# A change to a kernel

A Trainium2 kernel in Tile. Each change is traced through the code before it is run; then its result is given, and at the end why.

## The inputs

From the reference program:

~~~python
kernel_name = 'mk_conv_seq_d2_conv_nhwc128_c3e75e'
~~~

The reference program's inputs, by name, type and shape:

~~~text
x: float32 [8, 128, 128, 128]
L0_conv_w_qkv: float32 [128, 384]
L0_conv_w_out: float32 [128, 128]
L0_conv_b_out: float32 [128]
L0_conv_gamma: float32 [128]
L0_conv_beta: float32 [128]
L1_conv_Win: float32 [128, 512]
L1_conv_conv_w: float32 [256, 1, 3, 3]
L1_conv_conv_b: float32 [256]
L1_conv_Wxproj: float32 [256, 10]
L1_conv_dt_weight: float32 [4, 256, 8]
L1_conv_A_log: float32 [1024, 1]
L1_conv_D_param: float32 [1024]
L1_conv_dt_bias: float32 [1024]
L1_conv_gamma: float32 [256]
L1_conv_beta: float32 [256]
L1_conv_Wout: float32 [256, 128]
~~~

## The kernel

This version passes the check below. Parts that the changes do not touch are left out, as marked.

~~~python
from contextlib import ExitStack, contextmanager
import concourse.bass as bass
import concourse.tile as tile
from concourse import mybir
from concourse.masks import make_identity
from concourse._compat import with_exitstack
F32 = mybir.dt.float32
BF16 = mybir.dt.bfloat16
AF = mybir.ActivationFunctionType
ALU = mybir.AluOpType
AX = mybir.AxisListType
PSUM = bass.MemoryType.PSUM
DRAM = bass.MemoryType.DRAM
P = 128
B = 8
H = W = 128
L = H * W
NH, HD = 4, 32
NC2 = 2
R = 8
K = 4
GW = 4
GN = GW * H
NG = W // GW
CH = 1024
CW = CH // H
NCH = L // CH
EPS0 = 1e-3
EPS1 = 1e-5
NAT, TURN = 0, 1
def split3(nc, parts, x):
    for j in range(3):
        nc.vector.tensor_copy(parts[j], x)
        if j < 2:
            nc.vector.tensor_tensor(x, x, parts[j], ALU.subtract)
def pipeline(n, stages):
    for t in range(n + max(lag for lag, _ in stages)):
        for lag, stage in stages:
            if 0 <= t - lag < n:
                stage(t - lag)
def deepest_first(*stages):
    return [(i, s) for i, s in reversed(list(enumerate(stages)))]
@contextmanager
def in_order(tc):
    bb = tc.nc.cur_bb
    first = len(bb.bb.instructions)
    yield
    assert tc.nc.cur_bb is bb
    info = mybir.DependencyInfo(mybir.DependencyClass.NoSync, mybir.DependencyReason.DATA)
    last = {}
    for i in bb.bb.instructions[first:]:
        if i.engine in last:
            tc.add_manual_dep(i, last[i.engine].name, info, reason="in_order")
        last[i.engine] = i
@with_exitstack
def layer0(ctx: ExitStack, tc, xT, w_qkv, w_out, b_out, gamma, beta, win, x1, zs):
    nc = tc.nc
    const = ctx.enter_context(tc.tile_pool(name="l0c", bufs=1))
    xp = ctx.enter_context(tc.tile_pool(name="l0x", bufs=2))
    wp = ctx.enter_context(tc.tile_pool(name="l0w", bufs=3))
    sm = ctx.enter_context(tc.tile_pool(name="l0s", bufs=4))
    ps = ctx.enter_context(tc.tile_pool(name="l0p", bufs=7, space=PSUM))
    psc = ctx.enter_context(tc.tile_pool(name="l0pc", bufs=1, space=PSUM))
    ident = const.tile([P, P], F32, name="ident")
    make_identity(nc, ident)
    ones = const.tile([P, P], F32, name="ones")
    nc.vector.memset(ones, 1.0)
    half = const.tile([P, GW], F32, name="half")
    nc.vector.memset(half, -0.5)
    wq = const.tile([P, 3 * P], F32, name="wq")
    nc.sync.dma_start(wq, w_qkv)
    wz = const.tile([P, NC2 * P], F32, name="wz")
    nc.sync.dma_start(wz, win[:, NC2 * P :])
    wo = const.tile([P, P], F32, name="wo")
    nc.sync.dma_start(wo, w_out)
    bb = const.tile([P, GW, P], F32, name="bb")
    for i in range(GW):
        nc.sync.dma_start(bb[:, i, :], b_out.to_broadcast([P, P]))
    gb = const.tile([P, 2], F32, name="gb")
    nc.sync.dma_start(gb[:, 0:1], gamma)
    nc.sync.dma_start(gb[:, 1:2], beta)
    mean = const.tile([P, 2], F32, name="mean")
# ... lines 83 to 88 left out
    for i in range(3):
        vt = const.tile([P, GW, P + 1], F32, name=f"vt{i}")
        nc.vector.memset(vt[:, :, P : P + 1], 1.0)
        vts.append(vt)
    for i in range(2):
        cn = const.tile([P, P], F32, name=f"ctxn{i}")
        nc.vector.memset(cn, 0.0)
        ctxs.append(cn)
    def load(b):
        x = xp.tile([P, W, H], F32, name="x")
        for i in range(8):
            s = slice(16 * i, 16 * i + 16)
            nc.sync.dma_start(x[:, s, :], xT[b, :, s, :])
        return x
    def gate(b, x, g):
        v = x.rearrange("p w h -> p h w") if b % K >= 2 else x
        z = wp.tile([P, NC2, GW, P], F32, name="z", bufs=2)
        for c in range(NC2):
            pz = ps.tile([P, GW, P], F32, name="pz", tag="ps")
            nc.tensor.matmul(
                pz, wz[:, c * P : c * P + P], v[:, g * GW : (g + 1) * GW, :], start=True, stop=True
            )
            nc.scalar.activation(z[:, c], pz, AF.Silu)
        dst = zs[b].rearrange("c p l -> p c l")[:, :, g * GN : g * GN + GN]
        nc.sync.dma_start(dst, z.rearrange("p c w h -> p c (w h)"))
    def row_max(x, gate_of):
        mx = sm.tile([P, NG], F32, name="mx", bufs=2)
        for g in range(NG):
            pk = ps.tile([P, GW, P], F32, name="pk", tag="ps")
            for i in range(GW):
                nc.tensor.matmul(pk[:, i, :], x[:, g * GW + i, :], wq[:, P : 2 * P], start=True, stop=True)
            nc.vector.tensor_reduce(mx[:, g : g + 1], pk, AX.XY, ALU.max)
            if gate_of:
                gate(*gate_of, g)
        m = sm.tile([P, 1], F32, name="m")
        nc.vector.tensor_reduce(m, mx, AX.X, ALU.max)
        dg = sm.tile([P, P], F32, name="dg", bufs=2)
        nc.vector.tensor_scalar(dg, ident, m, None, ALU.mult)
        pm = ps.tile([P, P], F32, name="pm", tag="ps")
        nc.tensor.matmul(pm, ones, dg, start=True, stop=True)
        mb = sm.tile([P, 1, P], F32, name="mb", bufs=2)
        nc.scalar.copy(mb[:, 0, :], pm)
        return mb
    def context(b, x, mb):
        pc = psc.tile([P, P + 1], F32, name="pc")
        eks = {}
        def project(g):
            xg = x[:, g * GW : (g + 1) * GW, :]
            pk = ps.tile([P, GW, P], F32, name="pkT", tag="ps")
            nc.tensor.matmul(pk, wq[:, P : 2 * P], xg, start=True, stop=True)
            pv = ps.tile([P, GW, P], F32, name="pvT", tag="ps")
            nc.tensor.matmul(pv, wq[:, 2 * P : 3 * P], xg, start=True, stop=True)
            eks[g] = ek = wp.tile([P, GW, P], F32, name="ek")
            nc.vector.tensor_tensor(ek, pk, mb.to_broadcast([P, GW, P]), ALU.subtract)
            nc.scalar.copy(vts[g % 3][:, :, 0:P], pv)
            nc.scalar.activation(ek, ek, AF.Exp)
        def add(g):
            ek = eks.pop(g)
            for i in range(GW):
                nc.tensor.matmul(
                    pc, ek[:, i, :], vts[g % 3][:, i, :],
                    start=(g == 0 and i == 0), stop=(g == NG - 1 and i == GW - 1),
                )
        pipeline(NG, deepest_first(project, add))
        rs = sm.tile([P, 1], F32, name="rs")
        nc.vector.reciprocal(rs, pc[:, P : P + 1])
        cn = ctxs[b % 2]
        for h in range(NH):
            s = slice(HD * h, HD * h + HD)
            nc.vector.tensor_scalar(cn[s, s], pc[s, s], rs[s, :], HD**-0.5, ALU.mult, ALU.mult)
        return cn
    def attend(b, x, cn):
        qs, gs, os, vs = {}, {}, {}, {}
        def query(g):
            pq = ps.tile([P, GW * NH, HD], F32, name="pq", tag="ps")
            nc.tensor.matmul(pq, wq[:, 0:P], x[:, g * GW : (g + 1) * GW, :], start=True, stop=True)
            qm = sm.tile([P, GW * NH, 1], F32, name="qm")
            nc.vector.tensor_reduce(qm, pq, AX.X, ALU.max)
            qs[g] = q = wp.tile([P, GW * NH, HD], F32, name="q", bufs=4)
            nc.vector.tensor_tensor(q, pq, qm.to_broadcast([P, GW * NH, HD]), ALU.subtract)
            nc.scalar.activation(q, q, AF.Exp)
        def normalize(g):
            q = qs[g]
            t = sm.tile([P, GW * NH, 1], F32, name="qs")
            nc.vector.tensor_reduce(t, q, AX.X, ALU.add)
            nc.vector.reciprocal(t, t)
            nc.gpsimd.tensor_tensor(q, q, t.to_broadcast([P, GW * NH, HD]), ALU.mult)
        def through_wo(g):
            q = qs.pop(g).rearrange("p (w n) d -> p w (n d)", w=GW)
            pg = ps.tile([P, GW, P], F32, name="pg", tag="ps")
            for i in range(GW):
                nc.tensor.matmul(pg[:, i, :], q[:, i, :], wo, start=True, stop=True)
            gs[g] = gt = wp.tile([P, GW, P], F32, name="gt")
            nc.scalar.copy(gt, pg)
        def through_context(g):
            po = ps.tile([P, GW, P], F32, name="po", tag="ps")
            nc.tensor.matmul(po, cn, gs.pop(g), start=True, stop=True)
            os[g] = o = wp.tile([P, GW, P], F32, name="o", bufs=5)
            nc.vector.tensor_tensor(o, po, bb, ALU.add)
            vs[g] = sq = wp.tile([P, GW, P], F32, name="sq")
            nc.scalar.activation(sq, o, AF.Square)
        def variance(g):
            var = sm.tile([P, GW], F32, name="var")
            nc.vector.tensor_reduce(var, vs[g], AX.X, ALU.add)
            nc.gpsimd.tensor_scalar(var, var, 1.0 / P, EPS0, ALU.mult, ALU.add)
            vs[g] = rstd = sm.tile([P, GW, 1], F32, name="rstd")
            nc.gpsimd.tensor_tensor(rstd[:, :, 0], var, half, ALU.pow)
        def scale(g):
            o = os[g]
            nc.vector.tensor_tensor(o, o, vs.pop(g).to_broadcast([P, GW, P]), ALU.mult)
        def finish(g):
            o = os.pop(g)
            pt = ps.tile([P, GW, P], F32, name="pt", tag="ps")
            for i in range(GW):
                nc.tensor.transpose(pt[:, i, :], o[:, i, :], ident)
            y = wp.tile([P, GW, P], F32, name="x1t")
            nc.scalar.activation(y, pt, AF.Identity, bias=gb[:, 1:2], scale=gb[:, 0:1])
            xg = x[:, g * GW : (g + 1) * GW, :]
            nc.gpsimd.tensor_tensor(xg, y, xg, ALU.add)
            if g % 2 == 1:
                t = x[:, (g - 1) * GW : (g + 1) * GW, :].rearrange("p w h -> p (w h)")
                nc.sync.dma_start(x1[b][:, (g - 1) * GN : (g + 1) * GN], t)
        pipeline(
            NG,
            deepest_first(query, normalize, through_wo, through_context, variance, scale, finish),
        )
    x, before = load(0), None
    for b in range(B):
        mb = row_max(x, before)
        nxt = load(b + 1) if b + 1 < B else None
        cn = context(b, x, mb)
        attend(b, x, cn)
        x, before = nxt, (b, x)
    for g in range(NG):
        gate(*before, g)
@with_exitstack
def layer1_front(ctx: ExitStack, tc, x1, win, conv_w, conv_b, wxp, d_par, ubs, xds, xps, gs):
    nc = tc.nc
    const = ctx.enter_context(tc.tile_pool(name="l1c", bufs=1))
    big = ctx.enter_context(tc.tile_pool(name="l1b", bufs=1))
    io = ctx.enter_context(tc.tile_pool(name="l1i", bufs=2))
    wp = ctx.enter_context(tc.tile_pool(name="l1w", bufs=6))
    ps = ctx.enter_context(tc.tile_pool(name="l1p", bufs=4, space=PSUM))
    ident = const.tile([P, P], F32, name="ident1")
    make_identity(nc, ident)
    bsel = const.tile([P, P], F32, name="bsel")
    nc.vector.tensor_copy(bsel, ident[:, R : R + 1].to_broadcast([P, P]))
    one3 = const.tile([3, P], BF16, name="one3")
    nc.vector.memset(one3, 1.0)
    wi = const.tile([P, 4 * P], F32, name="wi")
    nc.sync.dma_start(wi, win)
    cw = const.tile([P, NC2, 9], F32, name="cw")
    nc.sync.dma_start(cw, conv_w.rearrange("(c p) t -> p c t", p=P))
    cb = const.tile([P, NC2], F32, name="cb")
    nc.sync.dma_start(cb, conv_b.rearrange("(c p) o -> p (c o)", p=P))
    wx = const.tile([P, NC2, R + 2], F32, name="wx")
    nc.sync.dma_start(wx, wxp.rearrange("(c p) r -> p c r", p=P))
    sd = const.tile([P, K, NC2], F32, name="sd")
    nc.sync.dma_start(sd, d_par.rearrange("(k c p) o -> p k (c o)", p=P, c=NC2))
    xbs, xdt = [], []
    for i in range(2):
        xb = const.tile([P, NC2, CW + 2, H + 2], F32, name=f"xb{i}")
        nc.gpsimd.memset(xb, 0.0)
        xbs.append(xb)
        xd = const.tile([P, CH], F32, name=f"xd{i}")
        nc.gpsimd.memset(xd, 0.0)
        xdt.append(xd)
    ures = big.tile([P, NC2, L], F32, name="ures")
    uturn = ures.rearrange("p c (w h) -> p c h w", h=H)
    def natural(b):
        x1s, xd, accs = {}, {}, {}
        def load(g):
            x1s[g] = t = io.tile([P, CH], F32, name="x1t", bufs=1)
            nc.sync.dma_start(t, x1[b][:, g * CH : g * CH + CH])
        def project(g):
            x = x1s.pop(g)
            xb = xbs[g % 2]
            for c in range(NC2):
                px = ps.tile([P, CW, H], F32, name="pxb", tag="ps")
                for hf in range(2):
                    nc.tensor.matmul(
                        px[:, hf * 4 : hf * 4 + 4, :], wi[:, c * P : c * P + P],
                        x[:, hf * 512 : hf * 512 + 512], start=True, stop=True,
                    )
                nc.scalar.copy(xb[:, c, 1 : CW + 1, 1 : H + 1], px)
            inner = slice(1, H + 1)
            if g == 0:
                nc.gpsimd.memset(xb[:, :, 0, :], 0.0)
            else:
                old = xbs[(g - 1) % 2]
                nc.scalar.copy(old[:, :, CW + 1, inner], xb[:, :, 1, inner])
                nc.scalar.copy(xb[:, :, 0, inner], old[:, :, CW, inner])
            if g == NCH - 1:
                nc.gpsimd.memset(xb[:, :, CW + 1, :], 0.0)
        def at(g, c, dw, dh):
            return xbs[g % 2][:, c, 1 + dw : 1 + dw + CW, 1 + dh : 1 + dh + H]
        def conv_back(g):
            accs[g] = []
            for c in range(NC2):
                acc = wp.tile([P, CW, H], F32, name="acc", tag="w")
                nc.scalar.activation(acc, at(g, c, 0, 0), AF.Copy, scale=cw[:, c, 4:5])
                for dh in (-1, 0, 1):
                    t = 3 * (dh + 1)
                    tap = io.tile([P, CW, H], F32, name="tap", bufs=3)
                    nc.scalar.activation(tap, at(g, c, -1, dh), AF.Copy, scale=cw[:, c, t : t + 1])
                    nc.gpsimd.tensor_tensor(acc, acc, tap, ALU.add)
                accs[g].append(acc)
        def conv_next(g):
            for c, acc in enumerate(accs[g]):
                for dw, dh in ((0, -1), (0, 1), (1, -1), (1, 0), (1, 1)):
                    t = 3 * (dh + 1) + dw + 1
                    nc.vector.scalar_tensor_tensor(
                        acc, at(g, c, dw, dh), cw[:, c, t : t + 1], acc, ALU.mult, ALU.add
                    )
        def finish(g):
            for c, acc in enumerate(accs.pop(g)):
                u = ures[:, c, g * CH : g * CH + CH]
                nc.scalar.activation(u, acc.rearrange("p w h -> p (w h)"), AF.Silu, bias=cb[:, c : c + 1])
        def by_rows(g):
            px = ps.tile([P, CH], F32, name="px", tag="ps")
            for hf in range(2):
                s = slice(hf * 512, hf * 512 + 512)
                for c in range(NC2):
                    u = ures[:, c, g * CH + hf * 512 : g * CH + hf * 512 + 512]
                    nc.tensor.matmul(px[0 : R + 2, s], wx[:, c, :], u, start=(c == 0), stop=(c == NC2 - 1))
            xd[g] = t = xdt[g % 2]
            nc.scalar.copy(t[0 : R + 2, :], px[0 : R + 2, :])
            nc.sync.dma_start(xds[b][:, g * CH : g * CH + CH], t[0 : R + 2, :])
        def by_b(g):
            t = xd.pop(g)
            pb = ps.tile([P, CH], F32, name="pb", tag="ps")
            for hf in range(2):
                s = slice(hf * 512, hf * 512 + 512)
                nc.tensor.matmul(pb[:, s], bsel, t[:, s], start=True, stop=True)
            for c in range(NC2):
                ub = wp.tile([P, CH], F32, name="ub", tag="w")
                nc.vector.tensor_tensor(ub, ures[:, c, g * CH : g * CH + CH], pb, ALU.mult)
                nc.sync.dma_start(ubs[b, NAT, c][:, g * CH : g * CH + CH], ub)
        pipeline(
            NCH,
            [
                (0, load), (2, conv_back), (3, finish), (5, by_b),
                (1, project), (4, by_rows), (2, conv_next),
            ],
        )
    def split(b):
        half = (R + 2) // 2
        for i in range(2):
            r = slice(i * half, i * half + half)
            x = wp.tile([P, half, H], F32, name="xw", tag="w")
            nc.sync.dma_start(x, xds[b].rearrange("r (w h) -> w r h", h=H)[:, r, :])
            pt = ps.tile([P, half, P], F32, name="ptx", tag="ps")
            for j in range(half):
                nc.tensor.transpose(pt[:, j, :], x[:, j, :], ident)
            y = wp.tile([P, half, W], F32, name="xh", tag="w")
            nc.scalar.copy(y, pt)
            for order, v in ((TURN, y), (NAT, x)):
                q = io.tile([P, 3, half, P], BF16, name="parts", tag="tap", bufs=3)
                split3(nc, [q[:, j] for j in range(3)], v)
                dst = xps[b, order].rearrange("j r (a e) -> a j r e", e=P)
                for j in range(3):
                    nc.sync.dma_start(dst[:, j, r, :], q[:, j])
    def turned(b):
        g, s = b % 2, b // 2
        def uf(c, i):
            m = NCH - 1 - i if s % 2 == 1 else i
            if s >= 2:
                v = uturn[:, c, m * CW : m * CW + CW, :]
            else:
                v = ures[:, c, m * CH : m * CH + CH].rearrange("p (a b) -> p a b", b=H)
            return v[:, ::-1, ::-1] if s % 2 == 1 else v
        def sums(i):
            for c in range(NC2):
                t = wp.tile([P, CW, H], F32, name="g", tag="w")
                d = sd[:, s, c : c + 1]
                dst = gs[g, c][:, i * CH : i * CH + CH].rearrange("p (a b) -> p a b", b=H)
                if s == 0:
                    nc.scalar.activation(t, uf(c, i), AF.Copy, scale=d)
                else:
                    nc.sync.dma_start(t, dst)
                    nc.vector.scalar_tensor_tensor(t, uf(c, i), d, t, ALU.mult, ALU.add)
                nc.sync.dma_start(dst, t)
        def by_b(i):
            br = io.tile([3, CH], BF16, name="br", tag="z")
            nc.sync.dma_start(br, xps[b, TURN, :, R, i * CH : i * CH + CH])
            pb = ps.tile([P, CW, W], F32, name="pbt", tag="ps")
            for hf in range(2):
                nc.tensor.matmul(
                    pb[:, hf * 4 : hf * 4 + 4, :], one3, br[:, hf * 512 : hf * 512 + 512],
                    start=True, stop=True,
                )
            for c in range(NC2):
                ub = wp.tile([P, CW, W], F32, name="ubt", tag="w")
                nc.vector.tensor_tensor(ub, uturn[:, c, i * CW : i * CW + CW, :], pb, ALU.mult)
                nc.sync.dma_start(ubs[b, TURN, c][:, i * CH : i * CH + CH], ub.rearrange("p h w -> p (h w)"))
        split(b)
        for i in range(NCH):
            sums(i)
        for i in range(NCH):
            by_b(i)
    for b in range(B):
        natural(b)
        turned(b)
@with_exitstack
def layer1_scan(ctx: ExitStack, tc, ubs, xps, zs, gs, dtw, dtb, a_log, gamma, beta, w_out, out):
    nc = tc.nc
    const = ctx.enter_context(tc.tile_pool(name="l2c", bufs=1))
    big = ctx.enter_context(tc.tile_pool(name="l2b", bufs=1))
    wp = ctx.enter_context(tc.tile_pool(name="l2w", bufs=3))
    sm = ctx.enter_context(tc.tile_pool(name="l2s", bufs=4))
    px = ctx.enter_context(tc.tile_pool(name="l2px", bufs=3, space=PSUM))
    pe = ctx.enter_context(tc.tile_pool(name="l2pe", bufs=1, space=PSUM))
    dram = ctx.enter_context(tc.tile_pool(name="l2d", bufs=1, space=DRAM))
    tc.strict_bb_all_engine_barrier()
    sa = const.tile([P, K, NC2], F32, name="sa")
    nc.sync.dma_start(sa, a_log.rearrange("(k c p) o -> p k (c o)", p=P, c=NC2))
    nc.scalar.activation(sa, sa, AF.Exp)
    nc.vector.tensor_scalar(sa, sa, -1.0, None, ALU.mult)
    D2 = 2 * P
    wparts = dram.tile([3, R, K, D2], BF16, name="wparts")
    bparts = dram.tile([3, K, D2], BF16, name="bparts")
    for dst, src, rows in ((wparts, dtw.rearrange("k r d -> r k d"), R), (bparts, dtb.rearrange("o (k d) -> o k d", d=D2), 1)):
        x = wp.tile([rows, K, D2], F32, name="w32", tag="sp", bufs=3)
        nc.sync.dma_start(x, src)
        q = wp.tile([rows, 3, K, D2], BF16, name="w16", tag="ub", bufs=4)
        split3(nc, [q[:, j] for j in range(3)], x)
        for j in range(3):
            if rows == 1:
                nc.sync.dma_start(dst[j : j + 1], q[:, j])
            else:
                nc.sync.dma_start(dst[j], q[:, j])
    NR = R + 2
    half = const.tile([P, GW, 2], F32, name="half2")
    nc.vector.memset(half, -0.5)
    rws, dws = [], []
    for i in range(3):
        t = const.tile([P, CH], BF16, name=f"rows{i}")
        nc.gpsimd.memset(t, 0.0)
        nc.gpsimd.memset(t[64:96, :], 1.0)
        rws.append(t)
    for i in range(2):
        t = const.tile([P, D2], BF16, name=f"dtw{i}")
        nc.gpsimd.memset(t, 0.0)
        dws.append(t)
    csel = const.tile([P, P], BF16, name="csel")
    nc.gpsimd.memset(csel, 0.0)
    nc.gpsimd.memset(csel[96:99, :], 1.0)
    wg = const.tile([P, NC2, P], F32, name="wg")
    nc.sync.dma_start(wg, w_out.rearrange("(c p) m -> p c m", p=P))
    gb = const.tile([P, 2, NC2], F32, name="gb2")
    nc.sync.dma_start(gb[:, 0, :], gamma.rearrange("(c p) o -> p (c o)", p=P))
    nc.sync.dma_start(gb[:, 1, :], beta.rearrange("(c p) o -> p (c o)", p=P))
    means = wp.tile([P, P], F32, name="means", tag="r", bufs=2)
    nc.vector.memset(means, 1.0 / (NC2 * P))
    mean = const.tile([P, 32], F32, name="mean2")
    nc.vector.memset(mean, 0.0)
    nc.vector.memset(mean[:, 0:1], 1.0 / (NC2 * P))
    sel = const.tile([P, NC2, 2], F32, name="sel")
    nc.vector.memset(sel, 0.0)
    for j in range(2):
        for hf in range(2):
            at = 32 * (2 * j + hf)
            nc.vector.memset(sel[at : at + 1, hf, j : j + 1], 1.0)
    pb = pe.tile([P, P], F32, name="pbw", tag="pt")
    for c in range(NC2):
        bt = wp.tile([P, P], F32, name="bt", tag="z", bufs=5)
        nc.vector.tensor_copy(bt, gb[:, 1, c : c + 1].to_broadcast([P, P]))
        nc.tensor.matmul(pb, bt, wg[:, c, :], start=(c == 0), stop=(c == NC2 - 1))
    bw = const.tile([P, P], F32, name="bw")
    nc.vector.tensor_copy(bw, pb)
    for c in range(NC2):
        nc.vector.tensor_scalar(wg[:, c, :], wg[:, c, :], gb[:, 0, c : c + 1], None, ALU.mult)
    pb = pe.tile([P, P], F32, name="pbm", tag="pt")
    for c in range(NC2):
        nc.tensor.matmul(pb, means, wg[:, c, :], start=(c == 0), stop=(c == NC2 - 1))
    for c in range(NC2):
        nc.vector.tensor_tensor(wg[:, c, :], wg[:, c, :], pb, ALU.subtract)
    y = big.tile([P, NC2, L], F32, name="y")
    yturn = y.rearrange("p c (w h) -> p c h w", h=H)
    class Slot:
        def __init__(self, n, o, s):
            self.o, self.s = o, s
            self.b, self.k = o // 4 + 2 * s, o % 4
            self.back = self.k % 2 == 1
            self.order = NAT if self.k >= 2 else TURN
            self.dt_image, dt_dir = 2 * self.k + self.b // 4, self.b % 4
            self.dt_order = NAT if dt_dir >= 2 else TURN
            self.dt_turned_back = self.back != (dt_dir % 2 == 1)
            self.y_turned = (self.order == TURN) != (s >= 2)
            self.y_back = s % 2 == 1
            self.dw = dws[n % 2]
        def weights(self):
            w = self.dw
            for i in range(3):
                for j in range(3):
                    at = NR * (3 * j + i)
                    nc.sync.dma_start(w[at : at + R, :], wparts[j, :, self.k, :])
            nc.sync.dma_start(w[9 * NR : 9 * NR + 3, :], bparts[:, self.s, :])
        def at(self, i):
            return NCH - 1 - i if self.back else i
        def y_at(self, i, hf):
            m = 2 * self.at(i) + hf
            if self.y_back:
                m = 2 * NCH - 1 - m
            if self.y_turned:
                v = yturn[:, :, m * GW : m * GW + GW, :]
            else:
                v = y[:, :, m * GN : m * GN + GN].rearrange("p c (a b) -> p c a b", b=H)
            return v[:, :, ::-1, ::-1] if self.y_back else v
    units = []
    for o in range(B):
        for s in ([3, 0, 1, 2] if o % 4 < 2 else [1, 2, 3, 0]):
            sl = Slot(len(units) // NCH, o, s)
            units += [(sl, i) for i in range(NCH)]
    ubt, sp, da, st = {}, {}, {}, {}
    def fill_y(o, m):
        nc.sync.dma_start(y[:, :, m * CH : m * CH + CH], gs[o // 4].rearrange("c p l -> p c l")[:, :, m * CH : m * CH + CH])
    def load_rows(n):
        sl, i = units[n]
        m = sl.at(i)
        if i == 0:
            sl.weights()
        rw = rws[n % 3]
        md = NCH - 1 - m if sl.dt_turned_back else m
        src = xps[sl.dt_image, sl.dt_order].rearrange("j r l -> (j r) l")
        for j in range(3):
            nc.sync.dma_start(rw[3 * NR * j : 3 * NR * j + 3 * NR, :], src[:, md * CH : md * CH + CH])
        nc.sync.dma_start(rw[96:99, :], xps[sl.b, sl.order, :, R + 1, m * CH : m * CH + CH])
    def load(n):
        sl, i = units[n]
        m = sl.at(i)
        ubt[n] = wp.tile([P, NC2, CH], F32, name="ubt", tag="ub", bufs=4)
        nc.sync.dma_start(ubt[n], ubs[sl.b, sl.order].rearrange("c p l -> p c l")[:, :, m * CH : m * CH + CH])
    def delta(n, c):
        sl, i = units[n]
        rw = rws[n % 3]
        da[n, c] = p = px.tile([P, CH], F32, name="px")
        for hf in range(2):
            if sl.dt_turned_back:
                src = rw[:, (1 - hf) * 512 : (1 - hf) * 512 + 512][:, ::-1]
            else:
                src = rw[:, hf * 512 : hf * 512 + 512]
            nc.tensor.matmul(p[:, hf * 512 : hf * 512 + 512], sl.dw[:, c * P : c * P + P], src, start=True, stop=True)
    def soften(n, c):
        sp[n, c] = t = wp.tile([P, CH], F32, name="sp", tag="sp", bufs=3)
        nc.scalar.activation(t, da[n, c], AF.Softplus)
    def decay(n, c):
        sl, i = units[n]
        nc.scalar.activation(da[n, c], sp[n, c], AF.Exp, scale=sa[:, sl.s, c : c + 1])
    def weigh(n, c):
        nc.gpsimd.tensor_tensor(ubt[n][:, c, :], ubt[n][:, c, :], sp.pop((n, c)), ALU.mult)
    def scan(n, c):
        sl, i = units[n]
        x, e = da[n, c], ubt[n][:, c, :]
        start = 0.0 if i == 0 else st[n - 1][:, c : c + 1]
        if sl.back:
            nc.vector.tensor_tensor_scan(e[:, ::-1], x[:, ::-1], e[:, ::-1], start, ALU.mult, ALU.add)
        else:
            nc.vector.tensor_tensor_scan(e, x, e, start, ALU.mult, ALU.add)
    def state(n):
        sl, i = units[n]
        st.pop(n - 1, None)
        if i < NCH - 1:
            st[n] = t = sm.tile([P, NC2], F32, name="state")
            at = 0 if sl.back else CH - 1
            nc.vector.tensor_reduce(t, ubt[n][:, :, at : at + 1], AX.X, ALU.max)
    cps, ts = {}, {}
    def spread(n, hf, tag):
        cps[n, hf] = p = pe.tile([P, 1, GN], F32, name="pc", tag=tag)
        nc.tensor.matmul(p[:, 0, :], csel, rws[n % 3][:, hf * 512 : hf * 512 + 512], start=True, stop=True)
# ... lines 559 to 572 left out
    def gather(n):
        sl, i = units[n]
        if n in ts:
            v = sl.y_at(i, 0).rearrange("p c a b -> p c b a")
            nc.vector.tensor_tensor(v, v, ts.pop(n), ALU.add)
    def add(n, hf):
        sl, i = units[n]
        if hf == 0 and sl.y_turned:
            return
        h = ubt[n][:, :, hf * 512 : hf * 512 + 512].rearrange("p c (a b) -> p c a b", b=H)
        v = sl.y_at(i, hf)
        for c in range(NC2):
            nc.gpsimd.tensor_tensor(v[:, c], v[:, c], h[:, c], ALU.add)
        if hf == 1:
            ubt.pop(n)
    zt, rst, pts = {}, {}, {}
    def piece(m, hf):
        return y[:, :, (2 * m + hf) * GN : (2 * m + hf + 1) * GN]
    def mirrored(o, m, hf):
        p = 2 * m + hf
        return 2 * NCH - 1 - p if o % 2 == 1 else p
    def fetch(o, m, hf):
        zt[m, hf] = z = wp.tile([P, NC2, GN], F32, name="z", bufs=5)
        p = mirrored(o, m, hf)
        nc.sync.dma_start(z, zs[o].rearrange("c p l -> p c l")[:, :, p * GN : p * GN + GN])
    def gate(o, m, hf):
        z, ym = zt[m, hf], piece(m, hf)
        nc.vector.tensor_tensor(z, ym[:, :, ::-1] if o % 2 == 1 else ym, z, ALU.mult)
        nc.scalar.activation(ym, z, AF.Square)
    def moments(o, m):
        pm = pe.tile([P, GN], F32, name="pm", tag="pt")
# ... lines 604 to 611 left out
        sr = wp.tile([P, GN], F32, name="sr", bufs=1)
        nc.scalar.copy(sr, pm)
        pts[m] = p = pe.tile([P, GW, NC2, 2], F32, name="pq", tag="pt")
        for w in range(GW):
            nc.tensor.matmul(p[:, w], sr[:, w * H : w * H + H], sel, start=True, stop=True)
    def deviation(o, m):
        mv = sm.tile([P, GW, NC2, 2], F32, name="mv")
        nc.vector.tensor_copy(mv, pts.pop(m))
        rst[m] = rstd = sm.tile([P, GW, NC2], F32, name="rstd")
        nc.vector.tensor_tensor(rstd, mv[:, :, :, 0], mv[:, :, :, 0], ALU.mult)
        nc.vector.tensor_tensor(rstd, mv[:, :, :, 1], rstd, ALU.subtract)
        nc.vector.tensor_scalar(rstd, rstd, 0.0, EPS1, ALU.max, ALU.add)
        nc.gpsimd.tensor_tensor(rstd, rstd, half, ALU.pow)
    def project(o, m, hf):
        z = zt.pop((m, hf))
        pts[m, hf] = po = pe.tile([P, GW, P], F32, name="po", tag="pt")
        for w in range(GW):
            for c in range(NC2):
                nc.tensor.matmul(po[:, w, :], z[:, c, w * H : w * H + H], wg[:, c, :], start=(c == 0), stop=(c == NC2 - 1))
    def store(o, m, hf):
        po, rstd = pts.pop((m, hf)), rst[m]
        r = wp.tile([P, GW, P], F32, name="r", bufs=2)
        for w in range(GW):
            nc.vector.scalar_tensor_tensor(r[:, w, :], po[:, w, :], rstd[:, w, hf : hf + 1], bw, ALU.mult, ALU.add)
        s = slice(mirrored(o, m, hf) * GW, mirrored(o, m, hf) * GW + GW)
        dst = out[o].rearrange("a e c -> e a c") if o % 4 >= 2 else out[o]
        nc.sync.dma_start(dst[:, s, :], r)
    after = {}
# ... lines 640 to 650 left out
    def tail(t):
        for stage, args in after.pop(t, []):
            stage(*args)
    for m in range(NCH):
        fill_y(0, NCH - 1 - m)
    N = len(units)
    def step(n):
        live = 0 <= n < N
        then = n + 1 < N
        before = 1 <= n <= N
        if before:
            emit(n - 1, 0)
            if 2 * n in busy:
                spread(n - 1, 1, "pc")
            emit(n - 1, 1)
            gather(n - 1)
        if n + 2 < N:
            load_rows(n + 2)
        if live:
            for c in range(NC2):
                decay(n, c)
            for c in range(NC2):
                weigh(n, c)
        if then:
            delta(n + 1, 0)
        tail(2 * n)
        if live:
            for c in range(NC2):
                scan(n, c)
            state(n)
        if then:
            soften(n + 1, 0)
            delta(n + 1, 1)
            soften(n + 1, 1)
        if live:
            spread(n, 0, "pc")
            if 2 * n + 2 not in busy:
                spread(n, 1, "pt")
        if before:
            add(n - 1, 0)
        tail(2 * n + 1)
        if before:
            add(n - 1, 1)
        if n + 3 < N:
            load(n + 3)
# ... lines 696 to 707 left out
def tile_kernel(ctx: ExitStack, tc, a, out):
    dram = ctx.enter_context(tc.tile_pool(name="dram", bufs=1, space=DRAM))
    x1 = dram.tile([B, P, L], F32, name="x1")
    ubs = dram.tile([B, 2, NC2, P, L], F32, name="ubs")
    xds = dram.tile([B, R + 2, L], F32, name="xds")
    xps = dram.tile([B, 2, 3, R + 2, L], BF16, name="xps")
    zs = dram.tile([B, NC2, P, L], F32, name="zs")
    gs = dram.tile([2, NC2, P, L], F32, name="gs")
# ... lines 716 to 727 left out
_ROWS = ("L0_conv_b_out", "L1_conv_dt_bias")
_COLUMNS = (
# ... lines 730 to 732 left out
def _laid_out(name, v):
    if name == "x":
        return v.transpose(0, 3, 2, 1)
    if name == "L1_conv_dt_weight":
        return v.transpose(0, 2, 1)
    if name == "L1_conv_conv_w":
        return v.reshape(v.shape[0], 9)
    if name in _ROWS:
        return v.reshape(1, -1)
    if name in _COLUMNS:
        return v.reshape(-1, 1)
    return v
def kernel(**inputs):
# ... lines 746 to 750 left out
    for name, v in inputs.items():
        v = np.ascontiguousarray(_laid_out(name, np.asarray(v)))
        arrays[f"in_{name}"] = v
        args[name] = nc.dram_tensor(f"in_{name}", v.shape, mybir.dt.from_np(v.dtype), kind="ExternalInput").ap()
    out = nc.dram_tensor("out_0", (B, H, W, P), F32, kind="ExternalOutput").ap()
# ... lines 756 to 760 left out
~~~

## The check

Each version is built for the chip and then run in the instruction-level simulator with its race detector on. The run must end, and the outputs must be finite and agree with the reference within bounds. A version can fail by a data race, a semaphore race, a deadlock, NaN or inf, wrong values, a read of memory that it has not written, or a refusal by the build. The simulator fills memory that was never written with NaN and refuses most reads of bytes that still belong to an earlier tile. Tile gives a tile its slot at its first write; tiles of one tag take their slots in the order in which the code first writes them, while other ready work may be reordered; a deadlock over slots is found when the kernel is built. The race detector takes semaphore waits and drains, with what follows from them, as order. Queue order serves between TensorE's matmuls and transposes, except in the row-tile case below; on another engine it does not order a compute instruction's write after an earlier compute instruction's read, whatever the distance. It also counts as data races, when nothing orders them, two engines on one PSUM bank and 32-partition quadrant, reads included; two matmuls from different row tiles of one tiling mode into one bank and quadrant; and two Pool instructions in which different Q7 cores both read or both write the same 16 partitions, the cores being counted from each operand's start partition. A wait on an engine's compute instruction covers its earlier compute instructions. Most reads of SBUF or PSUM bytes last written under another tensor's name are refused, padding included.

## Change 1, to the kernel above

~~~diff
--- before.py
+++ after.py
@@ -226,169 +226,273 @@
     nc = tc.nc
     const = ctx.enter_context(tc.tile_pool(name="l1c", bufs=1))
     big = ctx.enter_context(tc.tile_pool(name="l1b", bufs=1))
-    io = ctx.enter_context(tc.tile_pool(name="l1i", bufs=2))
-    wp = ctx.enter_context(tc.tile_pool(name="l1w", bufs=6))
-    ps = ctx.enter_context(tc.tile_pool(name="l1p", bufs=4, space=PSUM))
+    wp = ctx.enter_context(tc.tile_pool(name="l1w", bufs=3))
+    pa = ctx.enter_context(tc.tile_pool(name="l1pa", bufs=2, space=PSUM))
+    pj = ctx.enter_context(tc.tile_pool(name="l1pj", bufs=1, space=PSUM))
+    pm = ctx.enter_context(tc.tile_pool(name="l1pm", bufs=2, space=PSUM))
+    ON_PE = ((1, -1), (1, 1))
+    ON_ACT = ((-1, -1), (-1, 0), (-1, 1))
+    ON_DVE = ((0, -1), (0, 0), (0, 1), (1, 0))
+    def tap(dw, dh):
+        return 3 * (dh + 1) + dw + 1
     ident = const.tile([P, P], F32, name="ident1")
     make_identity(nc, ident)
-    bsel = const.tile([P, P], F32, name="bsel")
-    nc.vector.tensor_copy(bsel, ident[:, R : R + 1].to_broadcast([P, P]))
     one3 = const.tile([3, P], BF16, name="one3")
     nc.vector.memset(one3, 1.0)
-    wi = const.tile([P, 4 * P], F32, name="wi")
-    nc.sync.dma_start(wi, win)
     cw = const.tile([P, NC2, 9], F32, name="cw")
     nc.sync.dma_start(cw, conv_w.rearrange("(c p) t -> p c t", p=P))
     cb = const.tile([P, NC2], F32, name="cb")
     nc.sync.dma_start(cb, conv_b.rearrange("(c p) o -> p (c o)", p=P))
-    wx = const.tile([P, NC2, R + 2], F32, name="wx")
-    nc.sync.dma_start(wx, wxp.rearrange("(c p) r -> p c r", p=P))
+    wx = const.tile([P, NC2, 32], F32, name="wx")
+    nc.vector.memset(wx, 0.0)
+    nc.sync.dma_start(wx[:, :, 0 : R + 2], wxp.rearrange("(c p) r -> p c r", p=P))
+    bsel = const.tile([P, 2, P], F32, name="bsel")
+    for hf in range(2):
+        nc.vector.tensor_copy(bsel[:, hf, :], ident[:, 32 * hf + R : 32 * hf + R + 1].to_broadcast([P, P]))
     sd = const.tile([P, K, NC2], F32, name="sd")
     nc.sync.dma_start(sd, d_par.rearrange("(k c p) o -> p k (c o)", p=P, c=NC2))
-    xbs, xdt = [], []
+    wi = const.tile([P, NC2, P], F32, name="wi")
+    nc.sync.dma_start(wi, win[:, 0 : NC2 * P].rearrange("p (c m) -> p c m", c=NC2))
+    wt = const.tile([P, len(ON_PE), NC2, P], F32, name="wt")
+    ones = wp.tile([P, P], F32, name="ones1", tag="tb")
+    nc.vector.memset(ones, 1.0)
+    for j, d in enumerate(ON_PE):
+        for c in range(NC2):
+            dg = wp.tile([P, P], F32, name="dg1", tag="tb")
+            nc.vector.tensor_scalar(dg, ident, cw[:, c, tap(*d) : tap(*d) + 1], None, ALU.mult)
+            p = pm.tile([P, P], F32, name="pw", tag="m")
+            nc.tensor.matmul(p, ones, dg, start=True, stop=True)
+            nc.vector.tensor_tensor(wt[:, j, c, :], wi[:, c, :], p, ALU.mult)
+    xins, xbs, xdt = [], [], []
     for i in range(2):
+        xi = const.tile([P, CW + 1, H + 2], F32, name=f"xi{i}")
+        nc.gpsimd.memset(xi, 0.0)
+        xins.append(xi)
         xb = const.tile([P, NC2, CW + 2, H + 2], F32, name=f"xb{i}")
         nc.gpsimd.memset(xb, 0.0)
         xbs.append(xb)
-        xd = const.tile([P, CH], F32, name=f"xd{i}")
+        xd = const.tile([P, 512], F32, name=f"xd{i}")
         nc.gpsimd.memset(xd, 0.0)
         xdt.append(xd)
     ures = big.tile([P, NC2, L], F32, name="ures")
     uturn = ures.rearrange("p c (w h) -> p c h w", h=H)
-    def natural(b):
-        x1s, xd, accs = {}, {}, {}
-        def load(g):
-            x1s[g] = t = io.tile([P, CH], F32, name="x1t", bufs=1)
-            nc.sync.dma_start(t, x1[b][:, g * CH : g * CH + CH])
-        def project(g):
-            x = x1s.pop(g)
-            xb = xbs[g % 2]
+    inner = slice(1, H + 1)
+    N = B * NCH
+    accs, sums, pxs, prs, pbs, gls = {}, {}, {}, {}, {}, {}
+    def load(n):
+        b, g = divmod(n, NCH)
+        x = xins[n % 2]
+        cols = CW + 1 if g < NCH - 1 else CW
+        src = x1[b].rearrange("c (w h) -> c w h", h=H)[:, g * CW : g * CW + cols, :]
+        nc.sync.dma_start(x[:, 0:cols, inner], src)
+        if g == NCH - 1:
+            nc.gpsimd.memset(x[:, CW, :], 0.0)
+    def project(n, c):
+        pxs[n, c] = px = pj.tile([P, CW, H], F32, name="pxb", tag="pj")
+        for hf in range(2):
+            nc.tensor.matmul(
+                px[:, hf * 4 : hf * 4 + 4, :], wi[:, c, :], xins[n % 2][:, hf * 4 : hf * 4 + 4, inner],
+                start=True, stop=True,
+            )
+    def place(n, c):
+        g = n % NCH
+        xb, old = xbs[n % 2], xbs[(n - 1) % 2]
+        nc.scalar.copy(xb[:, c, 1 : CW + 1, inner], pxs.pop((n, c)))
+        if g == 0:
+            nc.gpsimd.memset(xb[:, c, 0, :], 0.0)
+        else:
+            nc.scalar.copy(old[:, c, CW + 1, inner], xb[:, c, 1, inner])
+            nc.scalar.copy(xb[:, c, 0, inner], old[:, c, CW, inner])
+        if g == NCH - 1:
+            nc.gpsimd.memset(xb[:, c, CW + 1, :], 0.0)
+    def at(n, c, dw, dh):
+        return xbs[n % 2][:, c, 1 + dw : 1 + dw + CW, 1 + dh : 1 + dh + H]
+    def taps_pe(n, c):
+        accs[n, c] = acc = pa.tile([P, CW, H], F32, name="acc", tag="acc")
+        for hf in range(2):
+            s = slice(hf * 4, hf * 4 + 4)
+            for j, (dw, dh) in enumerate(ON_PE):
+                x = xins[n % 2][:, hf * 4 + dw : hf * 4 + dw + 4, 1 + dh : 1 + dh + H]
+                nc.tensor.matmul(acc[:, s, :], wt[:, j, c, :], x, start=(j == 0), stop=(j == len(ON_PE) - 1))
+    def taps_act(n, c):
+        for j, d in enumerate(ON_ACT):
+            if j:
+                t = wp.tile([P, CW, H], F32, name="tap", tag="tb")
+            else:
+                t = wp.tile([P, CW, H], F32, name="tap", tag="ta", bufs=2)
+            nc.scalar.activation(t, at(n, c, *d), AF.Copy, scale=cw[:, c, tap(*d) : tap(*d) + 1])
+            if j:
+                nc.gpsimd.tensor_tensor(sums[n, c], sums[n, c], t, ALU.add)
+            else:
+                sums[n, c] = t
+    def taps_dve(n, c):
+        acc = accs[n, c]
+        nc.vector.tensor_tensor(acc, sums.pop((n, c)), acc, ALU.add)
+        for d in ON_DVE:
+            nc.vector.scalar_tensor_tensor(
+                acc, at(n, c, *d), cw[:, c, tap(*d) : tap(*d) + 1], acc, ALU.mult, ALU.add
+            )
+    def silu(n, c):
+        g = n % NCH
+        u = ures[:, c, g * CH : g * CH + CH]
+        nc.scalar.activation(u, accs.pop((n, c)).rearrange("p w h -> p (w h)"), AF.Silu, bias=cb[:, c : c + 1])
+    def rows(n):
+        g = n % NCH
+        prs[n] = p = pm.tile([2 * 32, 512], F32, name="pr", tag="m")
+        for c in range(NC2):
+            for hf in range(2):
+                u = ures[:, c, g * CH + hf * 512 : g * CH + hf * 512 + 512]
+                nc.tensor.matmul(p[32 * hf : 32 * hf + 32, :], wx[:, c, :], u, start=(c == 0), stop=(c == NC2 - 1))
+    def keep_rows(n):
+        b, g = divmod(n, NCH)
+        t = xdt[n % 2]
+        nc.scalar.copy(t[0:64, :], prs.pop(n))
+        for hf in range(2):
+            s = slice(g * CH + hf * 512, g * CH + hf * 512 + 512)
+            nc.sync.dma_start(xds[b][:, s], t[32 * hf : 32 * hf + R + 2, :])
+    def spread(n, hf):
+        pbs[n, hf] = p = pm.tile([P, 1, 512], F32, name="pb", tag="m")
+        nc.tensor.matmul(p[:, 0, :], bsel[:, hf, :], xdt[n % 2], start=True, stop=True)
+    def by_b(n):
+        b, g = divmod(n, NCH)
+        dst = ubs[b, NAT].rearrange("c p l -> p c l")
+        for hf in range(2):
+            s = slice(g * CH + hf * 512, g * CH + hf * 512 + 512)
+            u = ures[:, :, s]
+            ub = u if b < 4 else wp.tile([P, NC2, 512], F32, name="ub", tag="d", bufs=2)
+            nc.vector.tensor_tensor(ub, u, pbs.pop((n, hf)).to_broadcast([P, NC2, 512]), ALU.mult)
+            nc.sync.dma_start(dst[:, :, s], ub)
+    def sums_at(b, c, i):
+        return gs[b % 2, c][:, i * CH : i * CH + CH]
+    def load_sum(n, c):
+        b, g = divmod(n, NCH)
+        if b // 2 == 1:
+            gls[n, c] = gl = wp.tile([P, CH], F32, name="gl", tag="d", bufs=2)
+            nc.sync.dma_start(gl, sums_at(b, c, NCH - 1 - g))
+    def sum_d(n):
+        b, g = divmod(n, NCH)
+        s = b // 2
+        if s >= 2:
+            return
+        for c in range(NC2):
+            t = wp.tile([P, CH], F32, name="du", tag="tb")
+            nc.scalar.activation(t, ures[:, c, g * CH : g * CH + CH], AF.Copy, scale=sd[:, s, c : c + 1])
+            if s == 0:
+                nc.sync.dma_start(sums_at(b, c, g), t)
+            else:
+                gl = gls.pop((n, c))
+                nc.gpsimd.tensor_tensor(gl, gl, t[:, ::-1], ALU.add)
+                nc.sync.dma_start(sums_at(b, c, NCH - 1 - g), gl)
+    def split(b, i):
+        half = (R + 2) // 2
+        r = slice(i * half, i * half + half)
+        x = wp.tile([P, half, H], F32, name="xw", tag="tc", bufs=2)
+        nc.sync.dma_start(x, xds[b].rearrange("r (w h) -> w r h", h=H)[:, r, :])
+        pt = pj.tile([P, half, P], F32, name="ptx", tag="pj")
+        for j in range(half):
+            nc.tensor.transpose(pt[:, j, :], x[:, j, :], ident)
+        y = wp.tile([P, half, W], F32, name="xh", tag="tc", bufs=2)
+        nc.scalar.copy(y, pt)
+        for order, v in ((TURN, y), (NAT, x)):
+            q = wp.tile([P, 3, half, P], BF16, name="parts", tag="tb")
+            split3(nc, [q[:, j] for j in range(3)], v)
+            dst = xps[b, order].rearrange("j r (a e) -> a j r e", e=P)
+            for j in range(3):
+                nc.sync.dma_start(dst[:, j, r, :], q[:, j])
+    def turn(b):
+        for i in range(NCH):
             for c in range(NC2):
-                px = ps.tile([P, CW, H], F32, name="pxb", tag="ps")
-                for hf in range(2):
-                    nc.tensor.matmul(
-                        px[:, hf * 4 : hf * 4 + 4, :], wi[:, c * P : c * P + P],
-                        x[:, hf * 512 : hf * 512 + 512], start=True, stop=True,
-                    )
-                nc.scalar.copy(xb[:, c, 1 : CW + 1, 1 : H + 1], px)
-            inner = slice(1, H + 1)
-            if g == 0:
-                nc.gpsimd.memset(xb[:, :, 0, :], 0.0)
-            else:
-                old = xbs[(g - 1) % 2]
-                nc.scalar.copy(old[:, :, CW + 1, inner], xb[:, :, 1, inner])
-                nc.scalar.copy(xb[:, :, 0, inner], old[:, :, CW, inner])
-            if g == NCH - 1:
-                nc.gpsimd.memset(xb[:, :, CW + 1, :], 0.0)
-        def at(g, c, dw, dh):
-            return xbs[g % 2][:, c, 1 + dw : 1 + dw + CW, 1 + dh : 1 + dh + H]
-        def conv_back(g):
-            accs[g] = []
+                ub = wp.tile([P, CW, W], F32, name="ubt", tag="tb")
+                copy = nc.scalar.copy if (NC2 * i + c) % 5 in (1, 3) else nc.vector.tensor_copy
+                copy(ub, uturn[:, c, i * CW : i * CW + CW, :])
+                nc.sync.dma_start(ubs[b, TURN, c][:, i * CH : i * CH + CH], ub.rearrange("p h w -> p (h w)"))
+    def turn_sums(b, i):
+        s = b // 2
+        m = NCH - 1 - i if s % 2 == 1 else i
+        for c in range(NC2):
+            gl = wp.tile([P, CW, W], F32, name="glt", tag="d", bufs=2)
+            dst = sums_at(b, c, i).rearrange("p (a e) -> p a e", e=W)
+            nc.sync.dma_start(gl, dst)
+            t = wp.tile([P, CW, W], F32, name="dut", tag="tb")
+            nc.scalar.activation(t, uturn[:, c, m * CW : m * CW + CW, :], AF.Copy, scale=sd[:, s, c : c + 1])
+            nc.gpsimd.tensor_tensor(gl, gl, t[:, ::-1, ::-1] if s % 2 == 1 else t, ALU.add)
+            nc.sync.dma_start(dst, gl)
+    def turn_b(b, i):
+        br = wp.tile([3, CH], BF16, name="br", bufs=1)
+        nc.sync.dma_start(br, xps[b, TURN, :, R, i * CH : i * CH + CH])
+        dst = ubs[b, TURN].rearrange("c p l -> p c l")
+        for hf in range(2):
+            pb = pm.tile([P, 1, CW // 2, W], F32, name="pbt", tag="m")
+            nc.tensor.matmul(pb[:, 0], one3, br[:, hf * 512 : hf * 512 + 512], start=True, stop=True)
+            ub = wp.tile([P, NC2, CW // 2, W], F32, name="ubt", tag="tc", bufs=2)
+            a = i * CW + hf * CW // 2
+            nc.vector.tensor_tensor(
+                ub, uturn[:, :, a : a + CW // 2, :], pb.to_broadcast([P, NC2, CW // 2, W]), ALU.mult
+            )
+            s = slice(i * CH + hf * 512, i * CH + hf * 512 + 512)
+            nc.sync.dma_start(dst[:, :, s], ub.rearrange("p c h w -> p c (h w)"))
+    def turned(b):
+        if b < 4:
+            turn(b)
+            return
+        for i in range(NCH + 4):
+            if i < NCH:
+                turn_sums(b, i)
+            if i in (1, 2):
+                split(b, i - 1)
+            if i >= 4:
+                turn_b(b, i - 4)
+    def step(n):
+        live, then, later, before = 0 <= n < N, 0 <= n + 1 < N, 0 <= n + 2 < N, 1 <= n <= N
+        b, g = divmod(n, NCH)
+        if live:
+            taps_dve(n, 0)
+        if before:
+            keep_rows(n - 1)
+        if then:
+            project(n + 1, 1)
+            place(n + 1, 1)
+        if live:
+            taps_pe(n, 1)
+        if later:
+            load(n + 2)
+        if before:
+            for hf in range(2):
+                spread(n - 1, hf)
+        if before and g == 0:
+            by_b(n - 1)
+            turned(b - 1)
+        if then:
+            taps_act(n + 1, 0)
+        if live:
+            silu(n, 0)
+        if then:
+            taps_pe(n + 1, 0)
+        if later:
+            project(n + 2, 0)
+        if live:
+            taps_dve(n, 1)
+        if then:
+            taps_act(n + 1, 1)
+        if before and g != 0:
+            by_b(n - 1)
+        if live:
+            silu(n, 1)
+        if later:
+            place(n + 2, 0)
+        if live:
+            rows(n)
+            sum_d(n)
+        if before and b >= 1 and b <= 4 and g in (1, 2):
+            split(b - 1, g - 1)
+        if then:
             for c in range(NC2):
-                acc = wp.tile([P, CW, H], F32, name="acc", tag="w")
-                nc.scalar.activation(acc, at(g, c, 0, 0), AF.Copy, scale=cw[:, c, 4:5])
-                for dh in (-1, 0, 1):
-                    t = 3 * (dh + 1)
-                    tap = io.tile([P, CW, H], F32, name="tap", bufs=3)
-                    nc.scalar.activation(tap, at(g, c, -1, dh), AF.Copy, scale=cw[:, c, t : t + 1])
-                    nc.gpsimd.tensor_tensor(acc, acc, tap, ALU.add)
-                accs[g].append(acc)
-        def conv_next(g):
-            for c, acc in enumerate(accs[g]):
-                for dw, dh in ((0, -1), (0, 1), (1, -1), (1, 0), (1, 1)):
-                    t = 3 * (dh + 1) + dw + 1
-                    nc.vector.scalar_tensor_tensor(
-                        acc, at(g, c, dw, dh), cw[:, c, t : t + 1], acc, ALU.mult, ALU.add
-                    )
-        def finish(g):
-            for c, acc in enumerate(accs.pop(g)):
-                u = ures[:, c, g * CH : g * CH + CH]
-                nc.scalar.activation(u, acc.rearrange("p w h -> p (w h)"), AF.Silu, bias=cb[:, c : c + 1])
-        def by_rows(g):
-            px = ps.tile([P, CH], F32, name="px", tag="ps")
-            for hf in range(2):
-                s = slice(hf * 512, hf * 512 + 512)
-                for c in range(NC2):
-                    u = ures[:, c, g * CH + hf * 512 : g * CH + hf * 512 + 512]
-                    nc.tensor.matmul(px[0 : R + 2, s], wx[:, c, :], u, start=(c == 0), stop=(c == NC2 - 1))
-            xd[g] = t = xdt[g % 2]
-            nc.scalar.copy(t[0 : R + 2, :], px[0 : R + 2, :])
-            nc.sync.dma_start(xds[b][:, g * CH : g * CH + CH], t[0 : R + 2, :])
-        def by_b(g):
-            t = xd.pop(g)
-            pb = ps.tile([P, CH], F32, name="pb", tag="ps")
-            for hf in range(2):
-                s = slice(hf * 512, hf * 512 + 512)
-                nc.tensor.matmul(pb[:, s], bsel, t[:, s], start=True, stop=True)
-            for c in range(NC2):
-                ub = wp.tile([P, CH], F32, name="ub", tag="w")
-                nc.vector.tensor_tensor(ub, ures[:, c, g * CH : g * CH + CH], pb, ALU.mult)
-                nc.sync.dma_start(ubs[b, NAT, c][:, g * CH : g * CH + CH], ub)
-        pipeline(
-            NCH,
-            [
-                (0, load), (2, conv_back), (3, finish), (5, by_b),
-                (1, project), (4, by_rows), (2, conv_next),
-            ],
-        )
-    def split(b):
-        half = (R + 2) // 2
-        for i in range(2):
-            r = slice(i * half, i * half + half)
-            x = wp.tile([P, half, H], F32, name="xw", tag="w")
-            nc.sync.dma_start(x, xds[b].rearrange("r (w h) -> w r h", h=H)[:, r, :])
-            pt = ps.tile([P, half, P], F32, name="ptx", tag="ps")
-            for j in range(half):
-                nc.tensor.transpose(pt[:, j, :], x[:, j, :], ident)
-            y = wp.tile([P, half, W], F32, name="xh", tag="w")
-            nc.scalar.copy(y, pt)
-            for order, v in ((TURN, y), (NAT, x)):
-                q = io.tile([P, 3, half, P], BF16, name="parts", tag="tap", bufs=3)
-                split3(nc, [q[:, j] for j in range(3)], v)
-                dst = xps[b, order].rearrange("j r (a e) -> a j r e", e=P)
-                for j in range(3):
-                    nc.sync.dma_start(dst[:, j, r, :], q[:, j])
-    def turned(b):
-        g, s = b % 2, b // 2
-        def uf(c, i):
-            m = NCH - 1 - i if s % 2 == 1 else i
-            if s >= 2:
-                v = uturn[:, c, m * CW : m * CW + CW, :]
-            else:
-                v = ures[:, c, m * CH : m * CH + CH].rearrange("p (a b) -> p a b", b=H)
-            return v[:, ::-1, ::-1] if s % 2 == 1 else v
-        def sums(i):
-            for c in range(NC2):
-                t = wp.tile([P, CW, H], F32, name="g", tag="w")
-                d = sd[:, s, c : c + 1]
-                dst = gs[g, c][:, i * CH : i * CH + CH].rearrange("p (a b) -> p a b", b=H)
-                if s == 0:
-                    nc.scalar.activation(t, uf(c, i), AF.Copy, scale=d)
-                else:
-                    nc.sync.dma_start(t, dst)
-                    nc.vector.scalar_tensor_tensor(t, uf(c, i), d, t, ALU.mult, ALU.add)
-                nc.sync.dma_start(dst, t)
-        def by_b(i):
-            br = io.tile([3, CH], BF16, name="br", tag="z")
-            nc.sync.dma_start(br, xps[b, TURN, :, R, i * CH : i * CH + CH])
-            pb = ps.tile([P, CW, W], F32, name="pbt", tag="ps")
-            for hf in range(2):
-                nc.tensor.matmul(
-                    pb[:, hf * 4 : hf * 4 + 4, :], one3, br[:, hf * 512 : hf * 512 + 512],
-                    start=True, stop=True,
-                )
-            for c in range(NC2):
-                ub = wp.tile([P, CW, W], F32, name="ubt", tag="w")
-                nc.vector.tensor_tensor(ub, uturn[:, c, i * CW : i * CW + CW, :], pb, ALU.mult)
-                nc.sync.dma_start(ubs[b, TURN, c][:, i * CH : i * CH + CH], ub.rearrange("p h w -> p (h w)"))
-        split(b)
-        for i in range(NCH):
-            sums(i)
-        for i in range(NCH):
-            by_b(i)
-    for b in range(B):
-        natural(b)
-        turned(b)
+                load_sum(n + 1, c)
+    with in_order(tc):
+        for c in range(NC2):
+            load_sum(0, c)
+        for n in range(-2, N + 1):
+            step(n)
 @with_exitstack
 def layer1_scan(ctx: ExitStack, tc, ubs, xps, zs, gs, dtw, dtb, a_log, gamma, beta, w_out, out):
     nc = tc.nc
~~~

### Trace

1. Hunks in order.
 - Pools: `io`, `wp` (6) and `ps` (4) become `wp` (3), `pa` (2), `pj` (1) and `pm` (2), the last three in PSUM.
 - Constants: `wx` is padded to 32 columns, `bsel` gets two halves, `wi` keeps 256 columns, and `wt` (tap-scaled weights), `xins` with zero borders and `xdt` [P, 512] are set up.
 - The `natural` stages become per-`n` functions over N = 128 units: `load`, `project`, `place`, `taps_pe`, `taps_act`, `taps_dve`, `silu`, `rows`, `keep_rows`, `spread`, `by_b`.
 - `gs` handling becomes `load_sum`, `sum_d` and `turn_sums`. TURN handling becomes `turn` for b < 4 and `turn_b` otherwise.
 - `step(n)` runs for n = -2..128 under `in_order`.

2. PSUM space. `acc` is 8*128*4 = 4096 bytes, 2 banks, times 2 = 4. Tag `pj` holds `pxb` (2 banks) and `ptx` (2560 bytes, 2 banks), so 2. Tag `m` is 2048 bytes times 2 = 2 banks. The total is 8, which is exactly full and fits.

3. SBUF space in bytes.
 - `ures` takes 131072.
 - Constants: xi 2*4680 = 9360, xb 2*10400 = 20800, xd 4096, ident 512, one3 256, cw 72, cb 8, wx 256, bsel 1024, sd 32, wi 1024, wt 2048; together 39488.
 - `wp`: tb 12288, ta 8192, tc 8192, d 8192, br 2048; together 38912.
 - The total is 209472, with about 120 more for rounding. The Trainium skill's SBUF page gives about 208 KiB usable, 212992. It fits.

4. Are the PE taps right? `dg` is diag(cw[:, tap]), and `ones`.T @ `dg` puts cw[m] in every row, so `wt` = wi[k, m]*cw[m]. With dw = 1 and hf = 1 the rows of `xins` are 5..8, and row 8 = CW is loaded when g < 15 and memset when g = 15. Columns 0 and H+1 stay zero, because the DMA of `load` writes only `inner` and its memset writes 0.0. PE has 2 taps, ACT 3 and DVE 4, nine different ones, with index 3*(dh+1)+dw+1 as before.

5. Is `xins` overwritten early? In step n, `taps_pe(n, 1)` precedes `load(n + 2)`, which writes the same buffer. `project(n + 2, 0)` comes after the load. Closed by that order in `step`.

6. Halos in `xbs`. `taps_dve(n, 0)` needs row CW+1 of unit n, written by `place(n + 1, 0)` in step n-1. `taps_dve(n, 1)` follows `place(n + 1, 1)` in step n. `place(n + 2, 0)` overwrites xbs[n%2][:, 0] after `taps_dve(n, 0)` and after `taps_act(n, 0)` of step n-1. `taps_act(n + 1, 1)` comes after `place(n + 1, 1)`. At g = 15 the last row is memset; at the next g = 0 the `old` branch is skipped, so that zero stays. First trips: step -2 runs load(0), project(0,0), place(0,0). Step -1 runs project(0,1), place(0,1), load(1), the taps of 0, project(1,0), place(1,0). Every `pop` has its key.

7. `in_order` fixes each engine's order. Can a slot wait point forward and deadlock? By tag:
 - `acc`: only (n,1) is live when `taps_pe(n + 1, 0)` writes; `silu(n, 0)` stands before it. `taps_pe(n, 1)` follows `silu(n - 1, 1)`.
 - `ta`: at `taps_act(n + 1, 0)` only sums(n,1) is live, since `taps_dve(n, 0)` has read sums(n,0). `taps_act(n + 1, 1)` follows `taps_dve(n, 1)`.
 - `pj`: each `project` is followed by its `place` before the next one. `turned` stands after `place(n + 1, 1)` and before `project(n + 2, 0)`; the late `split` stands after `place(n + 2, 0)`.
 - `m`: pr(n-1) is read by `keep_rows` before both spreads. The two `pb` are read by `by_b` before `rows(n)`, and at g = 0 before `turned` and its `pbt`.
 - `d`: two `gl` live from the end of step n to `sum_d(n + 1)`. Only units of b = 2, 3 hold them, when `by_b` takes no `d` tile and `turned` takes none for b = 1, 2. At n = 64 they are already popped.
 - `tb`, `tc`, `br`: each use ends before the third (tb: fourth, br: second) first write.
 No wait points forward.

8. `rows`: two accumulation groups share one bank, at partitions 0-31 and 32-63, interleaved with start at c = 0. The Trainium skill's PSUM page makes zero regions per bank and quadrant, so neither clears the other's bits. Both use K = 128, so they are column tiles and not different row tiles. All 32 partitions are written because `wx` has 32 columns, zero past 9.

9. `keep_rows` copies 64 written partitions; xd partitions 64-127 are memset. `bsel[:, hf]` picks row 32*hf+8, which is row R of half hf. `xds` receives rows 0..9 of each half. `xdt[n % 2]` is rewritten two steps after its spreads. No unwritten byte is multiplied.

10. In-place product: `ub = u if b < 4`. Who still needs plain u? `rows(n)` and `sum_d(n)` run in step n, `by_b(n)` in step n+1. `turn_sums`, which reads `uturn`, runs only for b >= 4, where `ub` is a separate tile. For b < 4 `turn` copies u*B in turned order, which equals the old TURN product up to rounding. `silu(n, 0)` of the next image follows `turned(b - 1)` in step n, so no chunk is replaced early.

11. `gs` values. s = 0 writes chunk g. s = 1 reads chunk 15-g and adds t[:, ::-1], the same flat reversal as before. s = 2 and 3 run in `turn_sums` with the same m and flips. For b = 2, the loads start from what b = 0 wrote.

12. `split`. For b <= 3 it runs in the next image at g = 1, 2, after `keep_rows` of the last unit at g = 0. For b >= 4 it runs at i = 1, 2, and `turn_b(0)` at i = 4 reads row 8, written by split i = 1. Step 128 gives b = 8, g = 0: by_b(127) and turned(7) run. Every image gets both orders.

13. Operands. `taps_dve` has one PSUM input, and fp32 output in PSUM. Pool touches only SBUF tiles (`sums`, `tap`, `gl`, `du`, memsets). `uturn[:, :, a : a + CW // 2, :]` has three free dims, and the broadcast of `pb` needs no more. All DVE SBUF inputs start at partition 0.

14. Left out: `emit`, `moments`, and parts of `tile_kernel` and `kernel`; the call is not seen, but the signature is unchanged. The riskiest accesses are the in-place product, closed by `sum_d(n)` and `rows(n)` a step earlier, and the shared bank in `rows`, closed by the quadrant rule. The forecast is that the version passes.

Verdict before the run: it passes the check (chance of passing: 87 in 100).

### Result

The version passed the check. It also gave the right result on a Trainium2 chip.

## Why change 1 passed

A near version deadlocked:

~~~text
DeadlockException: Deadlock detected!
Tile pxb_18392 (needed by I-18393, InstMatmult from kernel.py::294) is waiting for a slot of tag 'pj' of pool 'l1pj' (bufs=1); all of that tag's slots are held by ptx_18357.
Tile xh_18363 (needed by I-18364, InstTensorCopy from kernel.py::393) is waiting for a slot of tag 'ta' of pool 'l1w' (bufs=3); all of that tag's slots are held by tap_18306, tap_18323, xw_18355.
If the tiles on a line above must be live at the same time, raise bufs= for their tag or give some of them another tag.
  line 860, in kernel: with tile.TileContext(nc) as tc:
~~~

From that version to this one (the hunks that bear on the fault; 7 others are left out):

~~~diff
--- before.py
+++ after.py
@@ -314,9 +313,12 @@
             s = slice(hf * 4, hf * 4 + 4)
             for j, (dw, dh) in enumerate(ON_PE):
-                x = xins[n % 3][:, hf * 4 + dw : hf * 4 + dw + 4, 1 + dh : 1 + dh + H]
+                x = xins[n % 2][:, hf * 4 + dw : hf * 4 + dw + 4, 1 + dh : 1 + dh + H]
                 nc.tensor.matmul(acc[:, s, :], wt[:, j, c, :], x, start=(j == 0), stop=(j == len(ON_PE) - 1))
     def taps_act(n, c):
         for j, d in enumerate(ON_ACT):
-            t = wp.tile([P, CW, H], F32, name="tap", tag="tb" if j else "ta")
+            if j:
+                t = wp.tile([P, CW, H], F32, name="tap", tag="tb")
+            else:
+                t = wp.tile([P, CW, H], F32, name="tap", tag="ta", bufs=2)
             nc.scalar.activation(t, at(n, c, *d), AF.Copy, scale=cw[:, c, tap(*d) : tap(*d) + 1])
             if j:
@@ -385,10 +387,10 @@
         half = (R + 2) // 2
         r = slice(i * half, i * half + half)
-        x = wp.tile([P, half, H], F32, name="xw", tag="ta")
+        x = wp.tile([P, half, H], F32, name="xw", tag="tc", bufs=2)
         nc.sync.dma_start(x, xds[b].rearrange("r (w h) -> w r h", h=H)[:, r, :])
         pt = pj.tile([P, half, P], F32, name="ptx", tag="pj")
         for j in range(half):
             nc.tensor.transpose(pt[:, j, :], x[:, j, :], ident)
-        y = wp.tile([P, half, W], F32, name="xh", tag="ta")
+        y = wp.tile([P, half, W], F32, name="xh", tag="tc", bufs=2)
         nc.scalar.copy(y, pt)
         for order, v in ((TURN, y), (NAT, x)):
@@ -423,5 +425,5 @@
             pb = pm.tile([P, 1, CW // 2, W], F32, name="pbt", tag="m")
             nc.tensor.matmul(pb[:, 0], one3, br[:, hf * 512 : hf * 512 + 512], start=True, stop=True)
-            ub = wp.tile([P, NC2, CW // 2, W], F32, name="ubt", tag="ta")
+            ub = wp.tile([P, NC2, CW // 2, W], F32, name="ubt", tag="tc", bufs=2)
             a = i * CW + hf * CW // 2
             nc.vector.tensor_tensor(
@@ -467,8 +471,8 @@
         if later:
             project(n + 2, 0)
+        if live:
+            taps_dve(n, 1)
         if then:
             taps_act(n + 1, 1)
-        if live:
-            taps_dve(n, 1)
         if before and g != 0:
             by_b(n - 1)
~~~

The likeliest break is a slot cycle, because `in_order` fixes every engine's order. After step n issues `taps_act(n + 1, 1)`, the first-tap tiles `sums[n + 1, 0]` and `sums[n + 1, 1]` stay live until `taps_dve` in step n+1. The late `split(b - 1, g - 1)` stands between.

In the near version `xw` and `xh` shared tag `ta` (bufs=3) with those taps. The message shows its slots held by two `tap` tiles and `xw_18355`, with `xh_18363` waiting; the taps are likely those of unit n+1. `xw` is last read by `split3`, which DVE runs after the `split3` that needs `xh`. The taps are freed only by the later `taps_dve`. `xh` is written by the copy that reads `ptx_18357`, so `pj` stays held too and `pxb_18392` waits.

Here `xw` and `xh` use `tag="tc", bufs=2`, shared only with the `ubt` of `turn_b`, so `split` needs no `ta` slot. `ta` has two slots. `taps_dve(n, 1)` now precedes `taps_act(n + 1, 1)`, so at most two first taps are live. The late `split` follows `place(n + 2, 0)`, which frees `pj`.

The deciding rule comes from the message and the code: a tile needs a slot whose holder's last reader is not queued behind it. The chip pass is reported.

The trace in hindsight. Step 7 decided it, walking `ta`, `pj` and the late `split`; it treated `tc` only in one summary line.
False in step 7: "each use ends before the third (tb: fourth, br: second) first write". `ones` is the first `tb` tile and is still read by the fourth matmul, after the fourth `tb` tile (the third `dg`) was written. The free slots are those of older `dg` tiles, so it is harmless.
Loose in step 6: of "the taps of 0", step -1 runs only `taps_act(0, 0)`, `taps_pe(0, 0)` and `taps_act(0, 1)`; `taps_pe(0, 1)` and both `taps_dve` run in step 0, which does no harm.
False in step 3: "about 120 more for rounding". At 32-byte rounding it is 96 (`xi` 48, `cw` 24, `cb` 24); the 209472 total is right.
The result settles the space, bank-sharing and in-place doubts. Step 14 leaned on left-out lines only for the call.

To carry over. When a Tile kernel pins each engine's order, count for every tag the tiles live across each inserted block, and check that a short-lived helper such as `split` does not share slots with tiles whose last reader is queued after it.
